# A change to a kernel

A Trainium2 kernel in raw Bass. Each change is traced through the code before it is run; then its result is given, and at the end why.

## The inputs

From the reference program:

~~~python
kernel_name = 'mk_gnn_ffn_d1_gnn_r32_6dbdd2'
~~~

The reference program's inputs, by name, type and shape:

~~~text
x: float32 [625, 512]
src: int32 [20000]
dst: int32 [20000]
edge_attr_8: float32 [20000, 8]
edge_attr_8_n2: float32 [20000, 8]
L0_gnn_Wqkv: float32 [512, 1536]
L0_gnn_bqkv: float32 [1536]
L0_gnn_Wo: float32 [512, 512]
L0_gnn_bo: float32 [512]
L0_gnn_ln1_g: float32 [512]
L0_gnn_ln1_b: float32 [512]
L0_gnn_W1: float32 [512, 2048]
L0_gnn_b1: float32 [2048]
L0_gnn_W2: float32 [2048, 512]
L0_gnn_b2: float32 [512]
L0_gnn_ln2_g: float32 [512]
L0_gnn_ln2_b: float32 [512]
L0_ffn_gate_w: float32 [8, 512]
L0_ffn_biases: float32 [8]
L0_ffn_w1: float32 [8, 512, 1024]
L0_ffn_w3: float32 [8, 512, 1024]
L0_ffn_w2: float32 [8, 1024, 512]
L0_ffn_sw1: float32 [512, 1024]
L0_ffn_sw3: float32 [512, 1024]
L0_ffn_sw2: float32 [1024, 512]
~~~

## The kernel

This version passes the check below. Parts that the changes do not touch are left out, as marked.

~~~python
from contextlib import ExitStack
import concourse.bass as bass
from concourse import mybir
P = 128
F32 = mybir.dt.float32
I32 = mybir.dt.int32
U32 = mybir.dt.uint32
F32R = mybir.dt.float32r
ALU = mybir.AluOpType
ACT = mybir.ActivationFunctionType
AX = mybir.AxisListType
N = 625
D = 512
DC = D // P
H = 8
DH = D // H
NE = 20000
FF = 4 * D
HID = 1024
HC = HID // P
EX = 8
NT = -(-N // P)
# ... lines 23 to 28 stand in the diff
BPT = P // BN
CT = 5
CHUNK = CT * P
EP, EJ = 125, NE // 125
REC = 2 + H
BIG = 1e30
TINY = 2.0 ** -64
STAGES = 6
UW = 256
UM = UW // P
UNITS = HID // UW
SLOT = 4096
CB = 2
CAP = CB * P
# ... lines 43 to 48 stand in the diff
def program(nc, x, src, dst, edge_attr_8, edge_attr_8_n2, Wqkv, bqkv, Wo, bo, ln1_g, ln1_b, W1, b1, W2, b2,
            ln2_g, ln2_b, gate_w, biases, w1, w3, w2, sw1, sw3, sw2, out):
    with ExitStack() as ctx:
        def sb(name, shape, dt=F32):
            return ctx.enter_context(nc.sbuf_tensor(name, shape, dt))
        semaphores = {}
        def sem(name):
            if name not in semaphores:
                semaphores[name] = ctx.enter_context(nc.semaphore(name))
            return semaphores[name]
        w_hi = sb("weights_hi", [P, 4 * SLOT])
        xs = sb("xs", [P, NT, D])
        hT = sb("hT", [P, DC, NP])
        vs = sb("vs", [P, NT, D])
        iota_n = sb("iota_n", [P, NP])
        ident = sb("ident", [P, P])
        ones = sb("ones", [P, P])
        below = sb("below", [P, P])
        small = sb("small", [P, 64])
        gate_sb = sb("gate", [P, 80])
        tab_f = sb("tab_f", [1, 3 * NB + 1])
        tab = sb("tab", [1, 2 * NB + 1], I32)
        most = sb("most", [1, 1], I32)
# ... lines 72 to 79 stand in the diff
        def two_slots(stage, name, n=2 * SLOT):
            return (memory(stage, f"weights_lo_{name}", [P, n]), memory(stage, f"work_{name}", [P, 12 * NP]))
        def all_slots(w_lo):
            return [w[:, i * SLOT:(i + 1) * SLOT] for w, n in ((w_lo, 2), (w_hi, 4)) for i in range(n)]
        with ExitStack() as graph_layer:
            wo = memory(graph_layer, "wo", [P, DC, D])
            with ExitStack() as attention_part:
                big = memory(attention_part, "big", [P, 16, NP])
# ... lines 88 to 94 stand in the diff
            work = memory(graph_layer, "work_ff", [P, 12 * NP])
            feed_forward(nc, sem, x, bo, ln2_g, ln2_b, b1, b2, wo, w_hi, xs, hT, vs, work, small, ident, psum)
        with ExitStack() as stage:
            w_lo, work = memory(stage, "weights_lo_shared", [P, 2 * SLOT]), memory(stage, "gate_work", [P, 1300])
            routing(nc, sem, w_in, gate_w, biases, w1, w3, w2, sw1, sw3, sw2, rows_d, all_slots(w_lo), xs, hT,
                    vs, work, gate_sb, iota_n, below, ones, most, small, ident, psum)
        experts_routed(nc, sem, w_in, w1, w3, w2, rows_d, y_d, out, all_slots(w_hi), xs, hT, vs, gate_sb, most, ident,
                       psum)
        with ExitStack() as stage:
            big = memory(stage, "big_all", [P, 16, NP])
            w_lo, work = two_slots(stage, "all")
            experts_all(nc, sem, w_in, w1, w3, w2, out, all_slots(w_lo), big, xs, hT, work, gate_sb, most, psum)
class Order:
    def __init__(self, eng, sem, base=0):
        self.eng, self.sem, self.base, self.n = eng, sem, base, 0
    def done(self, ins):
        ins.then_inc(self.sem, 1)
        self.n += 1
    def wait(self):
        self.eng.wait_ge(self.sem, self.base + self.n)
    def link(self, ins):
# ... lines 116 to 122 stand in the diff
    blk = free[:, 3 * EJ:4 * EJ]
    near = free[:, 4 * EJ:(4 + H) * EJ]
    path = free[:, (4 + H) * EJ:(4 + 2 * H) * EJ]
    rec = free[:, (4 + 2 * H) * EJ:(4 + 2 * H + REC) * EJ].rearrange("p (j c) -> p j c", c=REC)
    eq = w_hi[0:EP, 0:EJ * NB].rearrange("p (j b) -> p j b", b=NB)
    pos = w_hi[0:EP, EJ * NB:2 * EJ * NB].rearrange("p (j b) -> p j b", b=NB)
    rest_lo = w_lo[:, DC * 3 * D:]
# ... lines 130 to 133 left out
    zeros = rest_lo[:, 4 * EJ:4 * EJ + D]
    ends_t = small[0:2 * NB, 60:61]
    loaded, consts, edge_own, edge_turned, stored, tabled, poolown, eq_used = map(
        sem, ("edge_loaded", "edge_consts", "edge_own", "edge_turned", "edge_stored", "edge_tabled", "edge_poolown",
              "eq_used"))
    wqkv = w_lo[:, 0:DC * 3 * D].rearrange("p (c n) -> p c n", c=DC)
    w1 = w_hi[:, 0:DC * FF].rearrange("p (c n) -> p c n", c=DC)
    w2 = w_hi[:, 2 * SLOT:2 * SLOT + DC * FF].rearrange("p (c n) -> p c n", n=D)
    g1 = work[:, 0:D]
    s1 = work[:, D:2 * D]
    bv = work[:, 2 * D:3 * D]
    hrow = [work[:, (3 + i) * D:(4 + i) * D] for i in range(2)]
    stage = [work[:, (6 + i) * NP:(7 + i) * NP] for i in range(STAGES)]
    eps = small[:, 0:1]
    bqk_row = work[0:2 * DC, 5 * D:5 * D + P]
    bqk = small[:, 1:9]
    std = small[:, 10:15]
    rstd = small[:, 15:20]
# ... lines 152 to 160 stand in the diff
    scale = float(D) ** -0.5
# ... lines 162 to 171 stand in the diff
            sp.dma_start(wqkv, Wqkv.rearrange("(c p) n -> p c n", p=P)).then_inc(wqkv_in, 16)
            sp.dma_start(ints[:, 0, :], src.rearrange("(p j) -> p j", j=EJ)).then_inc(loaded, 16)
            sp.dma_start(ints[:, 1, :], dst.rearrange("(p j) -> p j", j=EJ)).then_inc(loaded, 16)
            sp.dma_start(near, edge_attr_8.rearrange("(p j) h -> p (j h)", j=EJ)).then_inc(loaded, 16)
            sp.dma_start(path, edge_attr_8_n2.rearrange("(p j) h -> p (j h)", j=EJ)).then_inc(loaded, 16)
# ... lines 177 to 183 stand in the diff
                         rec.rearrange("p j c -> p (j c)")).then_inc(stored, 16)
            sp.wait_ge(eq_used, 1)
            sp.dma_start(w1, W1.rearrange("(c p) n -> p c n", p=P)).then_inc(later_in, 16)
            sp.dma_start(w2, W2.rearrange("(c p) n -> p c n", p=P)).then_inc(later_in, 16)
            for i, (h, t) in enumerate(pairs):
                done = s_act if i % 2 == 0 else s_dve
                sp.wait_ge(done, i // 2 + 1)
                sp.dma_start(logits_d[t * BPT:(t + 1) * BPT, h, :, :].rearrange("b l s -> b l s"),
                             stage[i % STAGES]).then_inc(s_out[i % STAGES], 16)
# ... lines 193 to 199 stand in the diff
            pool.memset(xs[:, NT - 1, :], 0.0).then_inc(zeroed, 1)
            pool.memset(ident[:, :], 0.0).then_inc(poolown, 1)
            pool.memset(pad, 0.0).then_inc(poolown, 1)
            pool.memset(below[:, :], 1.0).then_inc(poolown, 1)
            pool.wait_ge(poolown, 3)
            pool.affine_select(out=ident[:, :], in_=ident[:, :], compare_op=ALU.not_equal, fill=1.0, base=0,
                               pattern=[[-1, P]], channel_multiplier=1).then_inc(consts, 1)
            pool.iota(iota_n[:, :], [[1, NP]], base=0, channel_multiplier=0, **exact).then_inc(consts, 1)
            pool.iota(e_up, [[1, EJ]], base=1, channel_multiplier=EJ, **exact).then_inc(consts, 1)
            pool.iota(e_down, [[-1, EJ]], base=NE, channel_multiplier=-EJ, **exact).then_inc(consts, 1)
            pool.memset(ones[:, :], 1.0).then_inc(consts, 1)
            pool.memset(pad.rearrange("p (t c) -> p t c", c=REC)[:, :, 1:2], -1.0).then_inc(consts, 2)
            pool.memset(zeros, 0.0).then_inc(consts, 1)
            pool.affine_select(out=below[:, :], in_=below[:, :], compare_op=ALU.is_gt, fill=0.0, base=0,
                               pattern=[[1, P]], channel_multiplier=-1).then_inc(consts, 1)
        @block.vector
        def _(dve):
# ... lines 217 to 225 stand in the diff
                    o.done(dve.bn_aggr(mv[:, t, :], stats[:, t, :]))
                o.wait()
                dve.wait_ge(stds, norm + 1)
                o.link(dve.reciprocal(rstd, std))
                if norm == 0:
                    for t in range(NT):
                        o.done(dve.tensor_scalar(xs[:, t, :], xs[:, t, :], mv[:, t, 0:1], rstd[:, t:t + 1],
                                                 ALU.subtract, ALU.mult))
                    o.wait()
            dve.wait_ge(vec_in, 64)
            dve.wait_ge(bqk_turned, 1)
            dve.tensor_scalar(bqk[:, 0:DC], psum[7][:, 0:DC], scale, None, ALU.mult).then_inc(bqk_ready, 1)
            dve.tensor_copy(bqk[:, DC:2 * DC], psum[7][:, DC:2 * DC]).then_inc(bqk_ready, 1)
            for t in range(NT):
                r = hrow[t % 2]
                if t >= 2:
                    dve.wait_ge(turned, t - 1)
                o.link(dve.scalar_tensor_tensor(out=r, in0=xs[:, t, :], scalar=mv[:, t, 0:1], in1=g1,
                                                op0=ALU.subtract, op1=ALU.mult))
                dve.scalar_tensor_tensor(out=r, in0=r, scalar=rstd[:, t:t + 1], in1=s1, op0=ALU.mult,
                                         op1=ALU.add).then_inc(rows, 1)
# ... lines 247 to 250 left out
            oe.done(dve.tensor_tensor(rec[:, :, 2:REC], near.rearrange("p (j h) -> p j h", h=H),
                                      path.rearrange("p (j h) -> p j h", h=H), ALU.add))
            oe.link(dve.tensor_scalar(blk_i, ints[:, 1, :], BN.bit_length() - 1, None, ALU.arith_shift_right))
            oe.link(dve.tensor_copy(blk, blk_i))
# ... lines 255 to 262 left out
            for t in range(NT):
                dve.wait_ge(v_ps, t + 1)
                dve.tensor_tensor(vs[:, t, :], psum[4 + t % 2][:, :], bv, ALU.add).then_inc(v_sb, 1)
# ... lines 266 to 273 left out
            dve.tensor_copy(tab[0:1, :], tab_f[0:1, 0:2 * NB + 1]).then_inc(tabled, 1)
            for i in range(1, len(pairs), 2):
                dve.wait_ge(s_ps, i + 1)
# ... lines 277 to 282 left out
        def _(act):
            for norm in range(2):
                act.wait_ge(own, 1 + 10 + 16 * norm)
                act.activation(std, mv[:, :, 1], ACT.Sqrt, bias=eps).then_inc(stds, 1)
            for t in range(NT):
                act.wait_ge(turned, t + 1)
                act.activation(hT[:, :, t * P:(t + 1) * P], psum[t % 2][:, :].rearrange("p (c n) -> p c n", c=DC),
                               ACT.Copy).then_inc(moved, 1)
            act.wait_ge(bqk_ready, 2)
            for m in range(2 * DC):
                for half in range(2):
                    i = 2 * m + half
                    act.wait_ge(qk_ps, i + 1)
                    act.activation(big[:, m, half * HALF:(half + 1) * HALF], psum[i % 4][:, 0:HALF], ACT.Identity,
                                   bias=bqk[:, m:m + 1], scale=scale if m < DC else 1.0).then_inc(qk_sb, 1)
            for i in range(0, len(pairs), 2):
                act.wait_ge(s_ps, i + 1)
# ... lines 300 to 303 left out
                act.activation(stage[i % STAGES][:, HALF:NP], b[:, 0:HALF], ACT.Copy).then_inc(s_act, 1)
        @block.tensor
        def _(pe):
            pe.wait_ge(consts, 9)
            pe.wait_ge(vec_in, 64)
            pe.transpose(psum[7][:, 0:2 * DC], bqk_row, ident[0:2 * DC, 0:2 * DC]).then_inc(bqk_turned, 1)
            for t in range(NT):
                pe.wait_ge(rows, t + 1)
                if t >= 2:
                    pe.wait_ge(moved, t - 1)
# ... lines 314 to 316 left out
                last.then_inc(turned, 1)
            pe.wait_ge(moved, NT)
            pe.wait_ge(wqkv_in, 16)
            for m in range(2 * DC):
                for half in range(2):
                    i = 2 * m + half
                    if i >= 4:
                        pe.wait_ge(qk_sb, i - 3)
# ... lines 325 to 327 left out
                    last.then_inc(qk_ps, 1)
            for t in range(NT):
                if t >= 2:
                    pe.wait_ge(v_sb, t - 1)
# ... lines 332 to 334 left out
                last.then_inc(v_ps, 1)
            pe.wait_ge(edge_own, 10)
            pe.transpose(psum[6][0:2 * NB, 0:EP], ends, ident[0:EP, 0:EP]).then_inc(edge_turned, 1)
# ... lines 338 to 340 left out
            pe.wait_ge(qk_sb, 4 * DC)
            pe.wait_ge(v_sb, NT)
            for i, (h, t) in enumerate(pairs):
# ... lines 344 to 346 left out
                if i >= 4:
                    pe.wait_ge(s_act if i % 2 == 0 else s_dve, i // 2 - 1)
# ... lines 349 to 352 left out
                last.then_inc(s_ps, 1)
def attention(nc, sem, rec_d, logits_d, big, hT, vs, iota_n, ident, ones, tab, small, psum):
    with ExitStack() as stage:
# ... lines 356 to 359 left out
        R = sb("bias_exp", [P, CT, P])
        Rhi, Rlo = ([sb(f"bias_exp_{name}{i}", [P, CT, P], F32R) for i in range(2)] for name in ("hi", "lo"))
        onehot = [sb(f"onehot{i}", [P, CT, NP], F32R) for i in range(2)]
        S = [sb(f"logits{i}", [P, NP]) for i in range(2)]
# ... lines 364 to 370 left out
        attention_blocks(nc, sem, rec_d, logits_d, big, hT, vs, iota_n, ident, ones, tab, small, psum,
                         X, R, Rhi, Rlo, onehot, S, L, PR, XM, rec, miss, minus_big, diag)
def attention_blocks(nc, sem, rec_d, logits_d, big, hT, vs, iota_n, ident, ones, tab, small, psum,
# ... lines 374 to 381 left out
    (consts, poolown, x_ready, xm_ready, xm_turned, own, diag_ready, rep_ready, d_done, r_ready, oh_ready,
     l_ready, g_ready, e_ready, inv_ready, p_ready, p_turned, pt_ready, o_ready, o_moved, w_ready, rhi_ready, rlo_ready, last_oh_ready) = map(sem, (
# ... lines 384 to 391 left out
    with nc.Block() as block:
# ... lines 393 to 427 left out
        def _(pool):
            longest = pool.value_load(tab[0:1, 2 * NB:2 * NB + 1], min_val=-NE, max_val=NE)
            with pool.If(longest < CHUNK + 1):
# ... lines 431 to 433 left out
                def biases(b, k, came):
# ... lines 435 to 441 left out
                    pool.tensor_tensor(m, m, m, ALU.mult).then_inc(poolown, 1)
# ... lines 443 to 447 left out
                    pool.tensor_tensor(X[k % 2].rearrange("p t (h d) -> p t h d", h=H),
                                       rec[k % 2][:, :, 2:REC].unsqueeze(3).broadcast_to([P, CT, H, BN]),
                                       m.unsqueeze(2).broadcast_to([P, CT, H, BN]), ALU.add).then_inc(x_ready, 1)
# ... lines 451 to 475 left out
        def _(dve):
            longest = dve.value_load(tab[0:1, 2 * NB:2 * NB + 1], min_val=-NE, max_val=NE)
            with dve.If(longest < CHUNK + 1):
# ... lines 479 to 489 left out
                def diagonal(b, k):
# ... lines 491 to 493 left out
                    dve.tensor_scalar(diag, ident[:, :], worst, -BIG / 10, ALU.mult, ALU.max).then_inc(diag_ready, 1)
# ... lines 495 to 498 left out
                def weights(b, k):
# ... lines 500 to 502 left out
                    dve.tensor_tensor_reduce(PR[:, 0:HALF], lo[:, 0:HALF], L[:, 0:HALF], 1.0, 1e-37, ALU.mult, ALU.add,
                                             total).then_inc(own, 1)
                    wait_past(dve, own, 2 * b + 1)
                    dve.tensor_tensor_reduce(PR[:, HALF:NP], hi[:, 0:HALF], L[:, HALF:NP], 1.0, total, ALU.mult,
                                             ALU.add, guard).then_inc(own, 1)
                    wait_past(dve, own, 2 * b + 2)
                    dve.reciprocal(inv, guard).then_inc(inv_ready, 1)
                def guards(b, k, came, further, came_on):
# ... lines 511 to 514 left out
                    dve.tensor_tensor_reduce(L, L, S[k % 2], -1.0, 3e38, ALU.add, ALU.min, nguard).then_inc(g_ready, 1)
# ... lines 516 to 552 left out
        def _(act):
            longest = act.value_load(tab[0:1, 2 * NB:2 * NB + 1], min_val=-NE, max_val=NE)
            with act.If(longest < CHUNK + 1):
# ... lines 556 to 573 left out
                def norm(b):
# ... lines 575 to 605 left out
        def _(pe):
            longest = pe.value_load(tab[0:1, 2 * NB:2 * NB + 1], min_val=-NE, max_val=NE)
            with pe.If(longest < CHUNK + 1):
                def turn_largest(b, k):
                    wait_past(pe, xm_ready, b + 1)
                    wait_past(pe, d_done, b)
                    pe.transpose(psT, XM[:, k % 2, :], ident[:, :]).then_inc(xm_turned, 1)
                def spread(b):
                    wait_past(pe, diag_ready, b + 1)
                    pe.matmul(psM, ones[:, :], diag, start=True, stop=True).then_inc(rep_ready, 1)
# ... lines 616 to 668 left out
def feed_forward(nc, sem, x, bo, ln2_g, ln2_b, b1, b2, wo, w_hi, xs, hT, vs, work, small, ident, psum):
    with ExitStack() as stage:
# ... lines 671 to 679 left out
        feed_forward_units(nc, sem, x, bo, ln2_g, ln2_b, b1, b2, wo, w_hi, xs, hT, vs, work, small, ident, psum,
                           rows_T, w1s, w2s, hid, h32)
def feed_forward_units(nc, sem, x, bo, ln2_g, ln2_b, b1, b2, wo, w_hi, xs, hT, vs, work, small, ident, psum,
                       rows_T, w1s, w2s, hid, h32):
    w1 = w_hi[:, 0:DC * FF].rearrange("p (c n) -> p c n", c=DC)
    w2 = w_hi[:, 2 * SLOT:2 * SLOT + DC * FF].rearrange("p (c n) -> p c n", n=D)
    g2, s2, bo_r, b2_r = (work[:, i * D:(i + 1) * D] for i in range(4))
    xin = work[:, 5 * D:10 * D].rearrange("p (t n) -> p t n", t=NT)
    hrow = [work[:, (10 + i) * D:(11 + i) * D] for i in range(2)]
    b1_row = work[0:FF // P, 12 * D:12 * D + P]
    b1c = vs[:, 0, 0:FF // P]
    eps = small[:, 0:1]
    std = small[:, 10:15]
    rstd = small[:, 15:20]
    mv = small[:, 20:30].rearrange("p (t c) -> p t c", c=2)
    stats = small[:, 30:60].rearrange("p (t c) -> p t c", c=6)
# ... lines 696 to 698 left out
    (vec_in, x_in, zeroed, own, stds, rows, turned, moved, rows_lo, o_ps, b1_turned, b1_ready, split_hi, split_lo, u_ps,
     u_sb, h_hi, h_lo, y_ps, y_sb, eps_set) = map(sem, (
# ... lines 701 to 703 left out
    with nc.Block() as block:
        @block.sync
        def _(sp):
            for to, vec in ((g2, ln2_g), (s2, ln2_b), (bo_r, bo), (b2_r, b2)):
                sp.dma_start(to, vec.rearrange("(a n) -> a n", a=1).broadcast_to([P, D])).then_inc(vec_in, 16)
            sp.dma_start(b1_row, b1.rearrange("(m p) -> m p", p=P)).then_inc(vec_in, 16)
# ... lines 710 to 716 stand in the diff
        @block.vector
        def _(dve):
            def weights_lo(m):
                dve.wait_ge(split_hi, 2 * m + 1)
                dve.tensor_tensor(w1s[m % 2][1], w1[:, :, m * P:(m + 1) * P], w1s[m % 2][0], ALU.subtract)\
                   .then_inc(split_lo, 1)
                dve.wait_ge(split_hi, 2 * m + 2)
                dve.tensor_tensor(w2s[m % 4][1], w2[:, m, :], w2s[m % 4][0], ALU.subtract).then_inc(split_lo, 1)
            o = Order(dve, own)
            dve.memset(eps, EPS).then_inc(eps_set, 1)
            weights_lo(0)
            def low_rows(t):
                dve.wait_ge(moved, t + 1)
# ... lines 730 to 732 left out
            def row(t):
                r = hrow[t % 2]
                dve.wait_ge(stds, t + 1)
                o.link(dve.reciprocal(rstd[:, t:t + 1], std[:, t:t + 1]))
                if t >= 2:
                    dve.wait_ge(turned, t - 1)
                o.link(dve.scalar_tensor_tensor(out=r, in0=xs[:, t, :], scalar=mv[:, t, 0:1], in1=g2,
                                                op0=ALU.subtract, op1=ALU.mult))
                dve.scalar_tensor_tensor(out=r, in0=r, scalar=rstd[:, t:t + 1], in1=s2, op0=ALU.mult,
                                         op1=ALU.add).then_inc(rows, 1)
            dve.wait_ge(vec_in, 80)
            for t in range(NT):
                o.done(dve.tensor_tensor(xs[:, t, :], xs[:, t, :], bo_r, ALU.add))
            o.wait()
            for t in range(NT):
                dve.wait_ge(o_ps, t + 1)
                dve.tensor_tensor(xs[:, t, :], xs[:, t, :], psum[t % 2][:, :], ALU.add).then_inc(h1_ready, 1)
                dve.wait_ge(h1_ready, t + 1)
                o.link(dve.bn_stats(stats[:, t, :], xs[:, t, :]))
# ... lines 752 to 760 left out
            dve.tensor_copy(b1c, psum[7][:, 0:MC]).then_inc(b1_ready, 1)
            for m in range(MC):
                if m + 1 < MC:
                    weights_lo(m + 1)
                dve.wait_ge(h_hi, m + 1)
# ... lines 766 to 772 stand in the diff
                dve.wait_ge(y_ps, t + 1)
                dve.tensor_tensor(xs[:, t, :], xs[:, t, :], psum[t][:, :], ALU.add).then_inc(y_sb, 1)
        @block.scalar
        def _(act):
            def weights_hi(m):
# ... lines 778 to 783 left out
            for t in range(NT + 1):
                if t < NT:
                    act.wait_ge(mv_ready, t + 1)
                    act.activation(std[:, t:t + 1], mv[:, t, 1:2], ACT.Sqrt, bias=eps).then_inc(stds, 1)
                if t:
                    act.wait_ge(turned, t)
                    act.activation(rows_T[0][:, :, (t - 1) * P:t * P],
                                   psum[2 + (t - 1) % 2][:, :].rearrange("p (c n) -> p c n", c=DC), ACT.Copy)\
                       .then_inc(moved, 1)
# ... lines 793 to 806 left out
        def _(pe):
            passes = ((0, 0), (0, 1), (1, 0))
            def turn(t):
                pe.wait_ge(rows, t + 1)
# ... lines 811 to 815 left out
                last.then_inc(turned, 1)
# ... lines 817 to 825 left out
            pe.wait_ge(vec_in, 80)
            pe.transpose(psum[7][:, 0:MC], b1_row, ident[0:MC, 0:MC]).then_inc(b1_turned, 1)
# ... lines 828 to 855 left out
def routing(nc, sem, w_in, gate_w, biases, w1, w3, w2, sw1, sw3, sw2, rows_d, slots, xs, hT, vs, work, gate_sb, iota_n,
            below, ones, most, small, ident, psum):
    with ExitStack() as stage:
# ... lines 859 to 868 left out
        routing_units(nc, sem, w_in, gate_w, biases, w1, w3, w2, sw1, sw3, sw2, rows_d, slots, xs, hT, vs, work,
                      gate_sb, iota_n, below, ones, most, small, ident, psum, rows_T, w1s, w3s, w2s, hid, h32, gated)
def routing_units(nc, sem, w_in, gate_w, biases, w1, w3, w2, sw1, sw3, sw2, rows_d, slots, xs, hT, vs, work, gate_sb,
                  iota_n, below, ones, most, small, ident, psum, rows_T, w1s, w3s, w2s, hid, h32, gated):
    gate_row = work[0:EX, 0:D]
    bias_r = work[:, D:D + EX]
    gate_t = work[:, D + 8:D + 8 + DC * EX].rearrange("p (c e) -> p c e", c=DC)
    names = gate_views(gate_sb)
    gates, prob, slot_i = names["gates"], names["prob"], names["slot_i"]
    sc, sbias, top, topb, pick0, pick1, cum, tot, base, picked = (
        work[:, D + 40 + 40 * i:D + 80 + 40 * i].rearrange("p (t e) -> p t e", t=NT) for i in range(10))
    idx = work[:, D + 600:D + 640].bitcast(U32).rearrange("p (t e) -> p t e", t=NT)
    idx_f = work[:, D + 640:D + 680].rearrange("p (t e) -> p t e", t=NT)
    psums = work[:, D + 680:D + 685]
    first_slot = work[:, D + 688:D + 696]
# ... lines 884 to 889 stand in the diff
    rstd = small[:, 15:20]
    mv = small[:, 20:30].rearrange("p (t c) -> p t c", c=2)
    stats = small[:, 30:60].rearrange("p (t c) -> p t c", c=6)
    (vec_in, own, stds, rows, turned, moved, gate_turned, sc_ps, best, exp_out, a_ps, a_sb, b_sb, y_ps, y_sb,
     picks_ready, cum_ps, slots_ready, scattered) = map(sem, (
         "ro_vec_in", "ro_own", "ro_stds", "ro_rows", "ro_turned", "ro_moved", "gate_turned", "sc_ps", "best",
# ... lines 896 to 902 stand in the diff
    def unit(n, a, m):
        return a[:, m, :] if n == 2 else a[:, :, m * P:(m + 1) * P]
    def split(n, m):
        return w2s[m % 4] if n == 2 else (w1s, w3s)[n][m % 2]
    up_bank = psum[NT:8]
    gate_ps, score_ps = psum[7][:, HALF:HALF + DC * EX], psum[NT - 1][:, 0:NT * EX]
    cum_bank, tot_bank = (psum[7][:, HALF + i * NT * EX:HALF + (i + 1) * NT * EX] for i in range(2))
    with nc.Block() as block:
        @block.sync
        def _(sp):
            sp.dma_start(gate_row, gate_w).then_inc(vec_in, 16)
            sp.dma_start(bias_r, biases.rearrange("(a n) -> a n", a=1).broadcast_to([P, EX])).then_inc(vec_in, 16)
            for u in range(UNITS):
                for n, (to, frm) in enumerate(shared):
                    cut = (slice(None), slice(u * UM, (u + 1) * UM)) if n == 2 else \
                        (slice(None), slice(None), slice(u * UW, (u + 1) * UW))
                    sp.dma_start(to[cut], frm[cut]).then_inc(shared_in[u], 16)
            for to, frm in expert_parts(slots, 3, w1[0], w3[0], w2[0]):
# ... lines 921 to 935 stand in the diff
            o = Order(dve, own)
            for t in range(NT):
                o.done(dve.bn_stats(stats[:, t, :], xs[:, t, :]))
            o.wait()
            for t in range(NT):
                o.done(dve.bn_aggr(mv[:, t, :], stats[:, t, :]))
            dve.wait_ge(stds, 1)
            o.link(dve.reciprocal(rstd, std))
            for t in range(NT):
                dve.tensor_scalar(vs[:, t, :], xs[:, t, :], mv[:, t, 0:1], rstd[:, t:t + 1], ALU.subtract,
                                  ALU.mult).then_inc(rows, 1)
            dve.wait_ge(gate_turned, 1)
            o.link(dve.tensor_copy(gate_t, gate_ps.rearrange("p (c e) -> p c e", c=DC)))
            for t in range(NT):
                dve.wait_ge(rows_hi, t + 1)
                cut = slice(t * P, (t + 1) * P)
                dve.tensor_tensor(rows_T[1][:, :, cut], hT[:, :, cut], rows_T[0][:, :, cut], ALU.subtract)\
# ... lines 953 to 957 left out
            def hidden(m, half):
# ... lines 959 to 963 left out
                dve.tensor_tensor(h32[m % 2][:, half * HALF:(half + 1) * HALF], gated[i % 2],
                                  up_bank[(2 * i + 1) % 3][:, 0:HALF], ALU.mult).then_inc(b_sb, 1)
# ... lines 966 to 989 left out
            for k, pick in enumerate((pick0, pick1)):
                o.done(dve.tensor_tensor(pick, iota_n[:, 0:EX].unsqueeze(1).broadcast_to([P, NT, EX]),
                                         idx_f[:, :, k:k + 1].broadcast_to([P, NT, EX]), ALU.is_equal))
            o.wait()
            dve.tensor_tensor(picked, pick0, pick1, ALU.add).then_inc(picks_ready, 1)
# ... lines 995 to 997 left out
            o.link(dve.tensor_scalar(prob, prob, 1.0, None, ALU.add))
            o.link(dve.reciprocal(prob, prob))
            o.link(dve.tensor_reduce(psums, prob, AX.X, ALU.add))
            o.link(dve.reciprocal(psums, psums))
            o.link(dve.tensor_tensor(prob, prob, psums.unsqueeze(2).broadcast_to([P, NT, 2]), ALU.mult))
            dve.wait_ge(cum_ps, 1)
            o.done(dve.memset(base[:, 0, :], 0.0))
            o.done(dve.tensor_scalar(first_slot, iota_n[:, 0:EX], float(CAP), None, ALU.mult))
# ... lines 1006 to 1008 left out
            dve.sem_inc(counts_taken, 1)
            chunk(3)
            for t in range(1, NT):
                o.link(dve.tensor_tensor(base[:, t, :], base[:, t - 1, :], tot[:, t - 1, :], ALU.add))
            chunk(4)
            o.link(dve.tensor_tensor(count, base[:, NT - 1, :], tot[:, NT - 1, :], ALU.add))
            o.link(dve.tensor_reduce(most_f, count, AX.X, ALU.max))
            o.done(dve.tensor_copy(most[0:1, 0:1], most_f[0:1, :]))
            o.link(dve.tensor_tensor(cum, cum, base, ALU.add))
            o.link(dve.tensor_tensor(cum, cum, first_slot.unsqueeze(1).broadcast_to([P, NT, EX]), ALU.add))
# ... lines 1019 to 1024 stand in the diff
            o.link(dve.tensor_tensor(gates, pick1, prob[:, :, 1:2].broadcast_to([P, NT, EX]), ALU.mult))
            o.done(dve.tensor_tensor(gates, gates, weighed, ALU.add))
            chunk(6)
            chunk(7)
            for t in range(NT):
                dve.wait_ge(y_ps, t + 1)
                dve.tensor_tensor(xs[:, t, :], xs[:, t, :], psum[t][:, :], ALU.add).then_inc(y_sb, 1)
        @block.scalar
        def _(act):
            act.wait_ge(own, 2 * NT)
            act.activation(std, mv[:, :, 1], ACT.Sqrt, bias=eps).then_inc(stds, 1)
            for t in range(NT):
                cut = slice(t * P, (t + 1) * P)
                act.wait_ge(turned, t + 1)
                act.activation(hT[:, :, cut], psum[2 + t % 2][:, :].rearrange("p (c n) -> p c n", c=DC),
                               ACT.Copy).then_inc(moved, 1)
                act.wait_ge(moved, t + 1)
                act.activation(rows_T[0][:, :, cut], hT[:, :, cut], ACT.Copy).then_inc(rows_hi, 1)
# ... lines 1043 to 1066 left out
        def _(pe):
            pe.wait_ge(vec_in, 32)
# ... lines 1069 to 1072 left out
            for t in range(NT):
                pe.wait_ge(rows, t + 1)
                if t >= 2:
                    pe.wait_ge(moved, t - 1)
# ... lines 1077 to 1079 left out
                last.then_inc(turned, 1)
            passes = ((0, 0), (0, 1), (1, 0))
            pe.wait_ge(rows_lo, NT)
            def up(m):
                for half in range(2):
                    for n in range(2):
                        k = 4 * m + 2 * half + n
                        if k == 14:
                            pe.wait_ge(counts_taken, 1)
# ... lines 1089 to 1107 left out
            pe.wait_ge(own, 2 * NT + 2)
# ... lines 1109 to 1114 left out
            for m in range(1, HC):
                up(m)
                if m == 1:
                    pe.wait_ge(own, 2 * NT + 3)
# ... lines 1119 to 1129 left out
def gate_views(gate_sb):
    return dict(gates=gate_sb[:, 0:NT * EX].rearrange("p (t e) -> p t e", t=NT),
                prob=gate_sb[:, 40:50].rearrange("p (t k) -> p t k", t=NT),
                slot_i=gate_sb[:, 60:70].bitcast(I32).rearrange("p (k t) -> p k t", k=2))
# ... lines 1134 to 1139 left out
def experts_routed(nc, sem, w_in, w1, w3, w2, rows_d, y_d, out, slots, xs, hT, vs, gate_sb, most, ident, psum):
    with ExitStack() as stage:
# ... lines 1142 to 1153 left out
        routed_units(nc, sem, w_in, w1, w3, w2, rows_d, y_d, out, slots, xs, hT, vs, gate_sb, most, ident, psum,
                     w1s, w3s, w2s, xT, hid, h32, gated, y_st)
def routed_units(nc, sem, w_in, w1, w3, w2, rows_d, y_d, out, slots, xs, hT, vs, gate_sb, most, ident, psum,
                 w1s, w3s, w2s, xT, hid, h32, gated, y_st):
    names = gate_views(gate_sb)
    prob, slot_i = names["prob"], names["slot_i"]
    got = (hT.rearrange("p c n -> p (c n)").rearrange("p (t n) -> p t n", t=NT), vs)
# ... lines 1161 to 1164 left out
    (x_turned, x_hi, x_lo, w_hi_ready, w_lo_ready, a_ps, a_sb, b_sb, h_hi, h_lo, y_ps, y_sb, sums,
     stored) = map(sem, (
         "xe_turned", "xe_hi", "xe_lo", "w_hi_ready", "w_lo_ready", "re_a_ps", "re_a_sb", "re_b_sb",
         "h_hi", "h_lo", "re_y_ps", "re_y_sb", "re_sums", "re_stored"))
    x_in = [sem(f"xe_in{i}") for i in range(2)]
# ... lines 1170 to 1178 left out
    with nc.Block() as block:
        @block.sync
        def _(sp):
            fullest = sp.value_load(most[0:1, 0:1], min_val=0, max_val=NP)
            with sp.If(fullest < CAP + 1):
                def number(v):
                    return v if isinstance(v, int) else sp.snap(v)
                def x_rows(first, k):
                    sp.dma_start(xrow[k], rows_d[bass.ds(first, CAP), :].rearrange("(b p) n -> p b n", p=P))\
                      .then_inc(x_in[k], 16)
                def store(first, blk):
                    sp.dma_start(y_d[bass.ds(first, P), :], y_st[blk]).then_inc(y_out[blk], 16)
                def expert(e, k, last):
                    next_e, x_first = number(e + 1), number((e + 2) * CAP)
                    split = [number((e * UNITS + u) * 3 + 3) for u in range(UNITS)]
                    y_first = [number((e - 1) * CAP + blk * P) for blk in range(CB)]
# ... lines 1195 to 1215 left out
                x_rows(CAP, 1)
                pair(0)
                with sp.Fori(1, PAIRS - 1) as j:
                    pair(j)
                pair(PAIRS - 1, True)
                for blk in range(CB):
# ... lines 1222 to 1231 stand in the diff
            with pool.If(fullest < CAP + 1):
# ... lines 1233 to 1243 stand in the diff
            fullest = dve.value_load(most[0:1, 0:1], min_val=0, max_val=NP)
            with dve.If(fullest < CAP + 1):
                def weights_lo(v, u, n):
                    to = ((w1s, w3s)[n][u % 2] if n < 2 else w2s[u])
                    wait_past(dve, w_hi_ready, v * 3 + (n + 1))
# ... lines 1249 to 1256 left out
                def hidden(v, u, m):
# ... lines 1258 to 1260 left out
                    dve.tensor_tensor(h32[u % 2][:, m, :], gated[m], psum[2 * m + 1][:, 0:CAP], ALU.mult)\
# ... lines 1262 to 1293 left out
                for t in range(NT):
                    n = P if t < NT - 1 else LAST
                    dve.wait_ge(got_in[t], 32)
                    for k in range(2):
                        if k:
                            dve.wait_ge(sums, 2 * t + 1)
                        dve.scalar_tensor_tensor(out=xs[0:n, t, :], in0=got[k][0:n, t, :],
                                                 scalar=prob[0:n, t, k:k + 1], in1=xs[0:n, t, :], op0=ALU.mult,
                                                 op1=ALU.add).then_inc(sums, 1)
        @block.scalar
        def _(act):
            fullest = act.value_load(most[0:1, 0:1], min_val=0, max_val=NP)
            with act.If(fullest < CAP + 1):
# ... lines 1307 to 1318 left out
                def gate(v, m):
                    wait_past(act, a_ps, v * UM + (m + 1))
                    wait_past(act, b_sb, v * UM + (m + 1 - UM))
                    act.activation(gated[m], psum[2 * m][:, 0:CAP], ACT.Silu).then_inc(a_sb, 1)
# ... lines 1323 to 1345 left out
        def _(pe):
            fullest = pe.value_load(most[0:1, 0:1], min_val=0, max_val=NP)
            with pe.If(fullest < CAP + 1):
                passes = ((0, 0), (0, 1), (1, 0))
                def turn(e, k, j):
                    wait_past(pe, x_in[k], j * 16 + 16)
# ... lines 1352 to 1402 left out
def experts_all(nc, sem, w_in, w1, w3, w2, out, slots, big, xs, hT, work, gate_sb, most, psum):
    gates = gate_views(gate_sb)["gates"]
    gated = [work[:, 6 * D + i * HALF:6 * D + (i + 1) * HALF] for i in range(2)]
    (a_ps, a_sb, b_sb, y_ps, y_sb, stored) = map(sem, (
        "re_a_ps", "re_a_sb", "re_b_sb", "re_y_ps", "re_y_sb", "re_stored"))
    with nc.Block() as block:
        @block.sync
        def _(sp):
            fullest = sp.value_load(most[0:1, 0:1], min_val=0, max_val=NP)
            with sp.If(fullest > CAP):
# ... lines 1413 to 1423 left out
                full, rest = node_tiles(out)
                sp.wait_ge(y_sb, NT * EX)
                sp.dma_start(full, xs[:, 0:NT - 1, :]).then_inc(stored, 16)
                sp.dma_start(rest, xs[0:LAST, NT - 1, :]).then_inc(stored, 16)
                sp.wait_ge(stored, 32)
        @block.vector
        def _(dve):
            fullest = dve.value_load(most[0:1, 0:1], min_val=0, max_val=NP)
            with dve.If(fullest > CAP):
                def expert(e, k):
                    for m in range(HC):
                        for half in range(2):
# ... lines 1436 to 1438 left out
                            dve.tensor_tensor(big[:, HC * k + m, half * HALF:(half + 1) * HALF], gated[i % 2],
                                              psum[2 * (i % 2) + 1][:, 0:HALF], ALU.mult).then_inc(b_sb, 1)
                    for t in range(NT):
                        wait_past(dve, y_ps, e * NT + (t + 1))
                        wait_past(dve, y_sb, e * NT + (t + 1 - NT))
                        dve.scalar_tensor_tensor(out=xs[:, t, :], in0=psum[4 + t % 2][:, :],
                                                 scalar=gates[:, t, bass.ds(e, 1)], in1=xs[:, t, :],
                                                 op0=ALU.mult, op1=ALU.add).then_inc(y_sb, 1)
# ... lines 1447 to 1494 left out
def attention_any(nc, sem, rec_d, logits_d, big, hT, vs, iota_n, ident, ones, tab, small, psum):
    with ExitStack() as stage:
# ... lines 1497 to 1499 left out
        attention_chunks(nc, sem, rec_d, logits_d, big, hT, vs, iota_n, ident, ones, tab, small, psum,
# ... lines 1501 to 1504 left out
def attention_chunks(nc, sem, rec_d, logits_d, big, hT, vs, iota_n, ident, ones, tab, small, psum,
# ... lines 1506 to 1522 left out
    with nc.Block() as block:
# ... lines 1524 to 1542 left out
        def _(pool):
            longest = pool.value_load(tab[0:1, 2 * NB:2 * NB + 1], min_val=-NE, max_val=NE)
            with pool.If(longest > CHUNK):
                pool.memset(minus_big, -BIG).then_inc(consts, 1)
                pool.memset(zeros, 0.0).then_inc(consts, 1)
                pool.memset(tiny, TINY).then_inc(consts, 1)
                pool.wait_ge(consts, 3)
                with pool.Fori(0, NB) as b:
                    for sweep in range(2):
                        with pool.Fori(0, NCH) as c:
# ... lines 1553 to 1558 left out
                            pool.tensor_tensor(miss, miss, miss, ALU.mult).then_inc(poolown, 1)
                            pool.wait_ge(poolown, v * 3 + 2)
                            pool.tensor_tensor(miss, miss, minus_big.unsqueeze(1).broadcast_to([P, CT, BN]),
                                               ALU.mult).then_inc(poolown, 1)
# ... lines 1563 to 1568 left out
        def _(dve):
            longest = dve.value_load(tab[0:1, 2 * NB:2 * NB + 1], min_val=-NE, max_val=NE)
            with dve.If(longest > CHUNK):
# ... lines 1572 to 1574 left out
                with dve.Fori(0, NB) as b:
                    dve.wait_ge(xm_turned, b + 1)
                    dve.memset(XM[:, 0, :], -BIG).then_inc(own, 1)
                    with dve.Fori(0, NCH) as c:
# ... lines 1579 to 1581 left out
                        dve.wait_ge(own, u + 1)
                        dve.tensor_reduce(XM[:, 1, :], X.rearrange("p t m -> p m t"), AX.X, ALU.max).then_inc(own, 1)
                        dve.wait_ge(own, u + 2)
                        dve.tensor_tensor(XM[:, 0, :], XM[:, 0, :], XM[:, 1, :], ALU.max).then_inc(own, 1)
                        dve.wait_ge(own, u + 3)
# ... lines 1587 to 1591 left out
                    dve.tensor_scalar(diag, ident[:, :], worst, -BIG / 10, ALU.mult, ALU.max).then_inc(diag_ready, 1)
# ... lines 1593 to 1606 left out
                    dve.tensor_tensor(L, L, S, ALU.add).then_inc(own, 1)
                    dve.wait_ge(own, b * (2 * NCH + 4) + (2 * NCH + 2))
# ... lines 1609 to 1611 left out
                    dve.tensor_tensor_reduce(PR[:, 0:HALF], lo[:, 0:HALF], L[:, 0:HALF], 1.0, 0.0, ALU.mult, ALU.add,
                                             total).then_inc(own, 1)
                    dve.wait_ge(own, b * (2 * NCH + 4) + (2 * NCH + 3))
                    dve.tensor_tensor_reduce(PR[:, HALF:NP], hi[:, 0:HALF], L[:, HALF:NP], 1.0, total, ALU.mult,
                                             ALU.add, guard).then_inc(own, 1)
                    dve.wait_ge(own, b * (2 * NCH + 4) + (2 * NCH + 4))
# ... lines 1618 to 1655 left out
        def _(pe):
            longest = pe.value_load(tab[0:1, 2 * NB:2 * NB + 1], min_val=-NE, max_val=NE)
            with pe.If(longest > CHUNK):
# ... lines 1659 to 1661 left out
                with pe.Fori(0, NT) as j:
                    with pe.Fori(0, BPT) as k:
                        b = j * BPT + k
                        pe.wait_ge(xm_ready, b + 1)
                        pe.transpose(psT, XM[:, 0, :], ident[:, :]).then_inc(xm_turned, 1)
                        pe.wait_ge(diag_ready, b + 1)
                        pe.matmul(psM, ones[:, :], diag, start=True, stop=True).then_inc(rep_ready, 1)
# ... lines 1669 to 1716 left out
~~~

## The check

Each version is built for the chip and then run in the instruction-level simulator with its race detector on. The run must end, and the outputs must be finite and agree with the reference within bounds. A version can fail by a data race, a semaphore race, a deadlock, NaN or inf, wrong values, a read of memory that it has not written, or a refusal by the build. The simulator fills memory that was never written with NaN and refuses most reads of bytes that still belong to an earlier tile.

## Change 1, to the kernel above

~~~diff
--- before.py
+++ after.py
@@ -23,6 +23,9 @@
 NP = NT * P
 HALF = NP // 2
 LAST = N - (NT - 1) * P
+EVEN = LAST // 16 * 16
+LAST_CUTS = ((0, EVEN), (EVEN, LAST))
+SPARE = P - LAST
 EPS = 1e-5
 BN = P // H
 NB = NP // BN
@@ -43,6 +46,8 @@
 def node_tiles(ap):
     full = ap[0:(NT - 1) * P, :].rearrange("(t p) n -> p t n", p=P)
     return full, ap[(NT - 1) * P:N, :]
+def row_cuts(t):
+    return ((0, P),) if t < NT - 1 else LAST_CUTS
 def wait_past(eng, sem, value):
     if not isinstance(value, int) or value > 0:
         eng.wait_ge(sem, value)
@@ -72,8 +77,8 @@
         psum = [ctx.enter_context(nc.psum_tensor(f"ps{i}", [P, 512], F32)) for i in range(8)]
         logits_d = nc.dram_tensor("logits_scratch", [NB, H, BN, NP], F32, kind="Internal").ap()
         rec_d = nc.dram_tensor("record_scratch", [NE + CHUNK, REC], F32, kind="Internal").ap()
-        rows_d = nc.dram_tensor("slot_rows", [EX * CAP, D], F32, kind="Internal").ap()
-        y_d = nc.dram_tensor("slot_results", [EX * CAP, D], F32, kind="Internal").ap()
+        rows_d = nc.dram_tensor("slot_rows", [EX * CAP + 2 * SPARE, D], F32, kind="Internal").ap()
+        y_d = nc.dram_tensor("slot_results", [EX * CAP + 2 * SPARE, D], F32, kind="Internal").ap()
         w_in = [sem(f"w_in{i}") for i in range(2)]
         def memory(stage, name, shape):
             return stage.enter_context(nc.sbuf_tensor(name, shape, F32))
@@ -88,7 +93,7 @@
                 with ExitStack() as stage:
                     w_lo, work = two_slots(stage, "before", DC * 3 * D + 4 * EJ + D)
                     projections(nc, sem, src, dst, edge_attr_8, edge_attr_8_n2, x, Wqkv, bqkv, Wo, W1, W2, ln1_g, ln1_b,
-                                rec_d, rows_d, logits_d, wo, w_lo, w_hi, big, xs, hT, vs, work, small, tab_f, tab,
+                                rec_d, rows_d, y_d, logits_d, wo, w_lo, w_hi, big, xs, hT, vs, work, small, tab_f, tab,
                                 iota_n, ident, ones, below, psum)
                 attention(nc, sem, rec_d, logits_d, big, hT, vs, iota_n, ident, ones, tab, small, psum)
                 attention_any(nc, sem, rec_d, logits_d, big, hT, vs, iota_n, ident, ones, tab, small, psum)
@@ -116,7 +121,7 @@
         self.done(ins)
         self.wait()
 def projections(nc, sem, src, dst, edge_attr_8, edge_attr_8_n2, x, Wqkv, bqkv, Wo, W1, W2, ln1_g, ln1_b, rec_d,
-                rows_d, logits_d, wo, w_lo, w_hi, big, xs, hT, vs, work, small, tab_f, tab, iota_n, ident, ones, below, psum):
+                rows_d, y_d, logits_d, wo, w_lo, w_hi, big, xs, hT, vs, work, small, tab_f, tab, iota_n, ident, ones, below, psum):
     free = big.rearrange("p a n -> p (a n)")[0:EP, 8 * NP:16 * NP]
     ints = free[:, 0:2 * EJ].bitcast(I32).rearrange("p (a j) -> p a j", a=2)
     blk_i = free[:, 2 * EJ:3 * EJ].bitcast(I32)
@@ -152,9 +157,10 @@
     mv = small[:, 20:30].rearrange("p (t c) -> p t c", c=2)
     stats = small[:, 30:60].rearrange("p (t c) -> p t c", c=6)
     pairs = [(h, t) for t in range(NT) for h in range(H)]
-    (x_in, vec_in, wqkv_in, later_in, zeroed, own, stds, rows, turned, moved, qk_ps, qk_sb, v_ps, v_sb, s_ps, s_act,
+    x_in = [sem(f"x_in{t}") for t in range(NT)]
+    (vec_in, wqkv_in, later_in, zeroed, own, stds, rows, turned, moved, qk_ps, qk_sb, v_ps, v_sb, s_ps, s_act,
      s_dve, bqk_ready) = map(sem, (
-        "x_in", "vec_in", "wqkv_in", "later_in", "tail_zeroed", "ln_own", "ln_stds", "h_rows", "h_turned", "h_moved",
+        "vec_in", "wqkv_in", "later_in", "tail_zeroed", "ln_own", "ln_stds", "h_rows", "h_turned", "h_moved",
         "qk_ps", "qk_sb", "v_ps", "v_sb", "s_ps", "s_act", "s_dve", "bqk_ready"))
     s_out = [sem(f"s_out{i}") for i in range(STAGES)]
     bqk_turned = sem("bqk_turned")
@@ -162,10 +168,12 @@
     with nc.Block() as block:
         @block.sync
         def _(sp):
-            full, rest = node_tiles(x)
+            for t in range(NT - 1):
+                sp.dma_start(xs[:, t, :], x[t * P:(t + 1) * P, :]).then_inc(x_in[t], 16)
             sp.wait_ge(zeroed, 1)
-            sp.dma_start(xs[:, 0:NT - 1, :], full).then_inc(x_in, 16)
-            sp.dma_start(xs[0:LAST, NT - 1, :], rest).then_inc(x_in, 16)
+            for r0, r1 in LAST_CUTS:
+                sp.dma_start(xs[r0:r1, NT - 1, :], x[(NT - 1) * P + r0:(NT - 1) * P + r1, :])\
+                  .then_inc(x_in[NT - 1], 16)
             sp.dma_start(bqk_row, bqkv[0:2 * D].rearrange("(m p) -> m p", p=P)).then_inc(vec_in, 16)
             for to, vec in ((g1, ln1_g), (s1, ln1_b), (bv, bqkv[2 * D:3 * D])):
                 sp.dma_start(to, vec.rearrange("(a n) -> a n", a=1).broadcast_to([P, D])).then_inc(vec_in, 16)
@@ -177,7 +185,8 @@
             sp.dma_start(wo[:, :, :], Wo.rearrange("(c p) n -> p c n", p=P)).then_inc(later_in, 16)
             sp.wait_ge(consts, 9)
             sp.dma_start(rec_d[NE:NE + CHUNK, :].rearrange("(p t) c -> p (t c)", t=CT), pad).then_inc(stored, 16)
-            sp.dma_start(rows_d.rearrange("(a p) n -> p a n", p=P),
+            sp.dma_start(y_d[EX * CAP:EX * CAP + 2 * SPARE, :], zeros[0:2 * SPARE, :]).then_inc(stored, 16)
+            sp.dma_start(rows_d[0:EX * CAP, :].rearrange("(a p) n -> p a n", p=P),
                          zeros.unsqueeze(1).broadcast_to([P, EX * CB, D])).then_inc(stored, 16)
             sp.wait_ge(edge_own, 3)
             sp.dma_start(rec_d[0:NE, :].rearrange("(p j) c -> p (j c)", j=EJ),
@@ -193,7 +202,7 @@
             for k in range(STAGES):
                 sp.wait_ge(s_out[k], 16 * len(pairs[k::STAGES]))
             sp.wait_ge(later_in, 48)
-            sp.wait_ge(stored, 48)
+            sp.wait_ge(stored, 64)
         @block.gpsimd
         def _(pool):
             exact = dict(allow_small_or_imprecise_dtypes=True)
@@ -217,9 +226,10 @@
             o = Order(dve, own)
             dve.memset(eps, EPS).then_inc(own, 1)
             o.n += 1
-            dve.wait_ge(x_in, 32)
             for norm in range(2):
                 for t in range(NT):
+                    if norm == 0:
+                        dve.wait_ge(x_in[t], 16 * len(row_cuts(t)))
                     o.done(dve.bn_stats(stats[:, t, :], xs[:, t, :]))
                 o.wait()
                 for t in range(NT):
@@ -710,7 +720,8 @@
             full, rest = node_tiles(x)
             sp.wait_ge(zeroed, 1)
             sp.dma_start(xin[:, 0:NT - 1, :], full).then_inc(x_in, 16)
-            sp.dma_start(xin[0:LAST, NT - 1, :], rest).then_inc(x_in, 16)
+            for r0, r1 in LAST_CUTS:
+                sp.dma_start(xin[r0:r1, NT - 1, :], rest[r0:r1, :]).then_inc(x_in, 16)
         @block.gpsimd
         def _(pool):
             pool.memset(xin[:, NT - 1, :], 0.0).then_inc(zeroed, 1)
@@ -766,7 +777,7 @@
                 dve.tensor_tensor(hid[m % 2][1], h32[m % 2], hid[m % 2][0], ALU.subtract).then_inc(h_lo, 1)
                 if 2 <= m < 2 + NT:
                     t = m - 2
-                    dve.wait_ge(x_in, 32)
+                    dve.wait_ge(x_in, 48)
                     o.link(dve.tensor_tensor(xin[:, t, :], xin[:, t, :], b2_r, ALU.add))
                     o.link(dve.tensor_tensor(xs[:, t, :], xs[:, t, :], xin[:, t, :], ALU.add))
             for t in range(NT):
@@ -884,6 +895,7 @@
     slot_f = work[:, D + 700:D + 710].rearrange("p (k t) -> p k t", k=2)
     count = work[:, D + 712:D + 720]
     most_f = work[:, D + 720:D + 721]
+    own_row, spare_slot = work[:, D + 722:D + 723], work[:, D + 724:D + 726]
     weighed = work[:, D + 740:D + 780].rearrange("p (t e) -> p t e", t=NT)
     eps = small[:, 0:1]
     std = small[:, 10:15]
@@ -896,7 +908,7 @@
          "ro_exp_out", "sh_a_ps", "sh_a_sb", "sh_b_sb", "sh_y_ps", "sh_y_sb", "picks_ready", "cum_ps",
          "slots_ready", "scattered"))
     shared_in = [sem(f"shared_in{i}") for i in range(UNITS)]
-    counts_taken = sem("counts_taken")
+    counts_taken, spares_own, spares_made = map(sem, ("counts_taken", "spares_own", "spares_made"))
     rows_hi, rows_lo, split_hi, split_lo, h_hi, h_lo = map(sem, ("sh_rows_hi", "sh_rows_lo", "sh_split_hi",
                                                                  "sh_split_lo", "sh_h_hi", "sh_h_lo"))
     shared = expert_parts(slots, 0, sw1, sw3, sw2)
@@ -921,15 +933,22 @@
                 sp.dma_start(to, frm).then_inc(w_in[0], 16)
         @block.gpsimd
         def _(pool):
+            pool.iota(spare_slot, [[SPARE, 2]], base=EX * CAP - LAST, channel_multiplier=1,
+                      allow_small_or_imprecise_dtypes=True).then_inc(spares_own, 1)
+            pool.memset(own_row, 1.0).then_inc(spares_own, 1)
+            pool.wait_ge(spares_own, 2)
+            pool.affine_select(out=own_row, in_=own_row, compare_op=ALU.is_ge, fill=0.0, base=LAST - 1,
+                               pattern=[[0, 1]], channel_multiplier=-1).then_inc(spares_made, 1)
+            pool.affine_select(out=spare_slot, in_=spare_slot, compare_op=ALU.is_ge, fill=0.0, base=-LAST,
+                               pattern=[[0, 2]], channel_multiplier=1).then_inc(spares_made, 1)
             pool.wait_ge(slots_ready, 1)
             fullest = pool.value_load(most[0:1, 0:1], min_val=0, max_val=NP)
             with pool.If(fullest < CAP + 1):
                 for t in range(NT):
-                    n = P if t < NT - 1 else LAST
                     for k in range(2):
                         pool.indirect_dma_start(
-                            out=rows_d, out_offset=bass.IndirectOffsetOnAxis(ap=slot_i[0:n, k, t:t + 1], axis=0),
-                            in_=vs[0:n, t, :], in_offset=None).then_inc(scattered, 16)
+                            out=rows_d, out_offset=bass.IndirectOffsetOnAxis(ap=slot_i[:, k, t:t + 1], axis=0),
+                            in_=vs[:, t, :], in_offset=None).then_inc(scattered, 16)
                 pool.wait_ge(scattered, 16 * 2 * NT)
         @block.vector
         def _(dve):
@@ -1019,6 +1038,10 @@
             for k, pick in enumerate((pick0, pick1)):
                 o.link(dve.tensor_tensor(weighed, pick, cum, ALU.mult))
                 o.link(dve.tensor_reduce(slot_f[:, k, :], weighed, AX.X, ALU.add))
+            dve.wait_ge(spares_made, 2)
+            last_tile = slot_f[:, :, NT - 1]
+            o.link(dve.scalar_tensor_tensor(out=last_tile, in0=last_tile, scalar=own_row, in1=spare_slot,
+                                            op0=ALU.mult, op1=ALU.add))
             dve.tensor_copy(slot_i, slot_f).then_inc(slots_ready, 1)
             chunk(5)
             o.link(dve.tensor_tensor(weighed, pick0, prob[:, :, 0:1].broadcast_to([P, NT, EX]), ALU.mult))
@@ -1222,10 +1245,10 @@
                     sp.wait_ge(y_sb, (EX - 1) * CB + (blk + 1))
                     store((EX - 1) * CAP + blk * P, blk)
                 for t in range(NT):
-                    n = P if t < NT - 1 else LAST
                     sp.wait_ge(sums, 2 * t + 2)
-                    sp.dma_start(out[t * P:t * P + n, :], xs[0:n, t, :]).then_inc(stored, 16)
-                sp.wait_ge(stored, 16 * NT)
+                    for r0, r1 in row_cuts(t):
+                        sp.dma_start(out[t * P + r0:t * P + r1, :], xs[r0:r1, t, :]).then_inc(stored, 16)
+                sp.wait_ge(stored, 16 * (NT - 1 + len(LAST_CUTS)))
         @block.gpsimd
         def _(pool):
             fullest = pool.value_load(most[0:1, 0:1], min_val=0, max_val=NP)
@@ -1233,11 +1256,10 @@
                 for blk in range(CB):
                     pool.wait_ge(y_out[blk], 16 * EX)
                 for t in range(NT):
-                    n = P if t < NT - 1 else LAST
                     for k in range(2):
                         pool.indirect_dma_start(
-                            out=got[k][0:n, t, :], out_offset=None, in_=y_d,
-                            in_offset=bass.IndirectOffsetOnAxis(ap=slot_i[0:n, k, t:t + 1], axis=0))\
+                            out=got[k][:, t, :], out_offset=None, in_=y_d,
+                            in_offset=bass.IndirectOffsetOnAxis(ap=slot_i[:, k, t:t + 1], axis=0))\
                             .then_inc(got_in[t], 16)
         @block.vector
         def _(dve):
~~~

### Trace

**Step 1. The diff, hunk by hunk.**
- Constants: `EVEN`, `LAST_CUTS`, `SPARE`, and the function `row_cuts`.
- `rows_d` and `y_d` grow by `2 * SPARE` rows.
- `y_d` is passed to `projections`, in both the call and the signature.
- `x_in` in `projections` becomes five semaphores, `x_in0` to `x_in4`. The load of `xs` is cut per tile, and the last tile in two.
- A new DMA zeroes the tail of `y_d`. The zeroing of `rows_d` is limited to `0:EX * CAP`, and the final `stored` wait goes from 48 to 64.
- The VectorE waits for `x_in[t]` inside the first norm.
- `feed_forward`: the last load of `xin` is split in two, and the wait goes from 32 to 48.
- `routing`: new views `own_row` and `spare_slot`, new semaphores `spares_own` and `spares_made`, four GpSimd instructions, full 128-row scatters, and one new VectorE instruction on `slot_f`.
- `experts_routed`: output stores are cut by `row_cuts`, and gathers cover 128 rows.

**Step 2. The constants.** NT is 5, so NP is 640 and LAST = 625 - 512 = 113. EVEN = 112, LAST_CUTS = ((0, 112), (112, 113)) and SPARE = 15. The two cuts cover rows 0 to 112 once each. EX * CAP = 8 * 256 = 2048, so both DRAM tensors have 2078 rows. The names are defined after `LAST` and before any use.

**Step 3. The load of x.** Tiles 0 to 3 now load before `sp.wait_ge(zeroed, 1)`. Can the memset hit them? It is `pool.memset(xs[:, NT - 1, :], 0.0)`, tile 4 only, and both tile-4 DMAs come after the wait. Their slices are x[512:624] into partitions 0:112 and x[624:625] into 112:113. The shapes agree.

**Step 4. The waits on x_in.** For t = 0 to 3, one DMA gives 16 and the wait is `16 * len(row_cuts(t))` = 16. For t = 4, two DMAs give 32 and the wait is 32. The Trainium skill's DMA page warns that a shared semaphore misleads when a wait asks for less than all the DMAs in flight. Here each wait is for the full total, so no partial landing can meet it. The second norm reads `xs` written by the VectorE itself, with `o.wait()` in between. The count on `own` is unchanged: 1 + 5 + 5 = 11 meets ScalarE's `1 + 10`, and the second trip is 11 + 1 + 5 + 10 = 27 = `1 + 10 + 16`.

**Step 5. Zeroing the spare rows.** The source is `zeros[0:30, :]`, with 512 columns; the destination is `y_d[2048:2078, :]`. Are the zeros written by then? `sp.wait_ge(consts, 9)` stands before it, and the increments are ident 1, iota_n 1, e_up 1, e_down 1, ones 1, pad 2, zeros 1, below 1: exactly 9, so the `zeros` memset is included. `stored` receives pad 16, y_d 16, rows_d 16 and rec 16, which is 64, the new wait. For `rows_d`, 2048 rows as (a p) give a = 16 = EX * CB, matching the broadcast source. The spare rows of `rows_d` stay unwritten here, so their readers are a question for step 9.

**Step 6. feed_forward.** `x_in` gets 16 for `full` and 16 for each of two cuts, 48 in all, and the wait is 48. `rest[r0:r1, :]` slices the 113-row view within bounds. The string behind this `x_in` stands in lines left out; the printed list of Python names shows nothing that would equal `x_in0` to `x_in4`.

**Step 7. The new views in `work`.** `own_row` is column D+722 and `spare_slot` is D+724 to D+725. Neighbours: `most_f` at D+720 and `weighed` from D+740. `slot_f` ends at D+710 and `count` at D+720. The ten gate arrays end at D+440, and `idx_f` ends at D+680. Nothing overlaps, and `gate_work` has 1300 columns against 1238 needed for these.

**Step 8. The GpSimd instructions.** The iota gives 1935 + p + 15k. For p = 113 that is 2048 and 2063, and for p = 127 it is 2062 and 2077. These are exact in fp32. Is the mask sense right? In the passing `ident` build, `not_equal` keeps where the expression holds and fills the diagonal. For `own_row` the expression is 112 - p >= 0, so 1.0 stays on p <= 112 and 0.0 elsewhere. For `spare_slot` it is p - 113 >= 0, so the index stays on p >= 113 and 0 elsewhere. The affine selects read what the iota and memset wrote; `pool.wait_ge(spares_own, 2)` stands between, and two increments exist. All operands are fp32 in SBUF, none in PSUM. The Block begins after earlier ones, and nothing printed before these instructions writes these columns.

**Step 9. The VectorE instruction and its neighbours.** `last_tile = slot_f[:, :, NT - 1]` is [128, 2] with step 5; `spare_slot` is [128, 2] and `own_row` [128, 1]. Who orders the preceding `tensor_reduce` into `slot_f`? It is an `o.link`, which waits for its own completion. The new one is also an `o.link`, so `tensor_copy(slot_i, slot_f)` reads the finished result. `dve.wait_ge(spares_made, 2)` needs both selects, and both are made before GpSimd waits for `slots_ready`, so no cycle arises. Both SBUF inputs start at partition 0, so the quadrant warning does not apply.

Does the added `own` increment disturb absolute waits? The printed ones are `2 * NT`, `2 * NT + 2` and `2 * NT + 3`, all met far earlier, and `Order` counts its own. Real rows get slot * 1 + 0. Padded rows get slot * 0 + spare, right if the old slot is finite; those rows already went through all 128 partitions of the routing arithmetic and began as a memset zero in `xs`.

**Step 10. The scatter.** It now reads `vs[:, 4, :]`, which `dve.tensor_scalar(vs[:, t, :], ...)` writes on all partitions. The largest index, 2077, is below 2078. Within one DMA the spare indices are 15 different rows, and k = 0 and k = 1 use disjoint sets, so no destination repeats, the condition that the Trainium skill's DMA page sets for indirect scatter. The printed `rows_d` reads start at expert offsets and take CAP rows, so they belong to 0 to 2047.

**Step 11. The gather and the stores.** Padded lanes read `y_d` rows 2048 to 2077. Are those written? Yes, by step 5's DMA, waited for by `stored` 64 in an earlier Block; expert stores end at row 2047. Gather destinations for rows 113 to 127 lie in the same columns of `hT` and `vs` as rows the passing code wrote, after `pool.wait_ge(y_out[blk], 16 * EX)`. VectorE still consumes `got[k][0:n, ...]` with its own `n`, at `got_in[t]` 32 from two gathers. Output stores: 4 + 2 = 6 DMAs, wait 16 * 6 = 96. The same `re_stored` in `experts_all` waits for 32, but its branch `fullest > CAP` excludes this one. No removed `n` is used by a printed line.

**Step 12. Weighing.** Every count agrees and every index is in range. The riskiest new access is the padded-lane gather from `y_d`; `sp.dma_start(y_d[EX * CAP:EX * CAP + 2 * SPARE, :], zeros[0:2 * SPARE, :])`, with the wait for 64, closes it. What remains is small: unseen semaphore names and the builder's view of a zero-step select pattern. The forecast is a pass.

Verdict before the run: it passes the check (chance of passing: 90 in 100).

### Result

The version passed the check. It also gave the right result on a Trainium2 chip.

## Why change 1 passed

A near version failed with a data race:

~~~text
RaceCondition: Single-core race (core 0)
WRITE(slot_rows) without proper synchronization with prior op WRITE(slot_rows) that updates scattered to 144, but this WRITE only waited on scattered >= 0. Both are SDMA packets (numbered per (queue, engine) ring, over the whole run, in the order their producers registered them): prior is packet #8 on SWDGE queue 0 (qPoolDynamic) engine 12; current is packet #9 on SWDGE queue 0 (qPoolDynamic) engine 12: same ring (engine 12), but no packet from #8 up to (not including) #9 carries DMB or WB, and a bit on the later packet itself orders nothing before it. Remedy: DMB or WB on the earlier packet ( [cut]
[cut]
~~~

From that version to this one (the hunks that bear on the fault; 2 others are left out):

~~~diff
--- before.py
+++ after.py
@@ -26,5 +26,5 @@
 EVEN = LAST // 16 * 16
 LAST_CUTS = ((0, EVEN), (EVEN, LAST))
-SPARE = P - LAST + 1
+SPARE = P - LAST
 EPS = 1e-5
 BN = P // H
@@ -78,6 +78,6 @@
         logits_d = nc.dram_tensor("logits_scratch", [NB, H, BN, NP], F32, kind="Internal").ap()
         rec_d = nc.dram_tensor("record_scratch", [NE + CHUNK, REC], F32, kind="Internal").ap()
-        rows_d = nc.dram_tensor("slot_rows", [EX * CAP + SPARE, D], F32, kind="Internal").ap()
-        y_d = nc.dram_tensor("slot_results", [EX * CAP + SPARE, D], F32, kind="Internal").ap()
+        rows_d = nc.dram_tensor("slot_rows", [EX * CAP + 2 * SPARE, D], F32, kind="Internal").ap()
+        y_d = nc.dram_tensor("slot_results", [EX * CAP + 2 * SPARE, D], F32, kind="Internal").ap()
         w_in = [sem(f"w_in{i}") for i in range(2)]
         def memory(stage, name, shape):
@@ -896,5 +896,5 @@
     count = work[:, D + 712:D + 720]
     most_f = work[:, D + 720:D + 721]
-    own_row, spare_slot = work[:, D + 722:D + 723], work[:, D + 723:D + 724]
+    own_row, spare_slot = work[:, D + 722:D + 723], work[:, D + 724:D + 726]
     weighed = work[:, D + 740:D + 780].rearrange("p (t e) -> p t e", t=NT)
     eps = small[:, 0:1]
@@ -934,5 +934,5 @@
         @block.gpsimd
         def _(pool):
-            pool.iota(spare_slot, [[1, 1]], base=EX * CAP - LAST, channel_multiplier=1,
+            pool.iota(spare_slot, [[SPARE, 2]], base=EX * CAP - LAST, channel_multiplier=1,
                       allow_small_or_imprecise_dtypes=True).then_inc(spares_own, 1)
             pool.memset(own_row, 1.0).then_inc(spares_own, 1)
@@ -1041,5 +1041,6 @@
             dve.wait_ge(spares_made, 2)
             last_tile = slot_f[:, :, NT - 1]
-            o.link(dve.tensor_scalar(last_tile, last_tile, own_row, spare_slot, ALU.mult, ALU.add))
+            o.link(dve.scalar_tensor_tensor(out=last_tile, in0=last_tile, scalar=own_row, in1=spare_slot,
+                                            op0=ALU.mult, op1=ALU.add))
             dve.tensor_copy(slot_i, slot_f).then_inc(slots_ready, 1)
             chunk(5)
~~~

The easiest place to break is the last tile's two full-height scatters into `rows_d`. Partitions 113 to 127 hold no node, yet `slot_i[:, k, t:t + 1]` now gives each an index for both k = 0 and k = 1, and the loop puts no wait between the two DMAs.

The line that keeps this right is `pool.iota(spare_slot, [[SPARE, 2]], base=EX * CAP - LAST, channel_multiplier=1`. With `SPARE = P - LAST` = 15, k = 0 gets rows 2048 to 2062 and k = 1 gets rows 2063 to 2077. Both fit the 2078 rows of `rows_d`.

The near version made one column with `[[1, 1]]` and added it to both k through `tensor_scalar`. Rows 2048 to 2062 were then written by both DMAs. Its message names two writes to `slot_rows`, the prior one bringing `scattered` to 144 = 9 × 16. The ninth scatter is t = 4, k = 0, so the pair is likely that one and t = 4, k = 1.

The rule comes from the message and the Trainium skill's DMA page: two DMAs on the same engine and queue are not ordered in their writes. Here disjoint destinations keep them apart, not a wait. What the chip would do with the near version was not run.

The trace in hindsight. The forecast was right. Step 10 decided it: "k = 0 and k = 1 use disjoint sets", which step 8's indices support (2048 and 2063 at p = 113, 2062 and 2077 at p = 127). Step 10 cites the page's rule for repeats within one DMA; the near race was between two DMAs.

Step 5 has one slip: the spare rows are called "a question for step 9", but step 10 takes them up. The other counts hold on recount: `consts` 9, `stored` 64, `own` 11 and 27, output wait 96.

Step 12 calls the `y_d` gather the riskiest access; the near run points to the scatter.

Step 6's semaphore names, step 9's finite padded slots and step 10's range of `rows_d` reads rested partly on left-out lines. The pass settles the doubt over the zero-step select pattern.

To carry over. When a scatter is widened so that padding rows also write, list the dump rows of every DMA in flight together, not only within one, and check that the sets are disjoint or that a completion wait stands between them.
